# A change to a kernel

A Trainium2 kernel in raw Bass. Each change is traced through the code before it is run; then its result is given, and at the end why.

## The inputs

From the reference program:

~~~python
kernel_name = 'mk_adaln_d2_jaxref_r8_059e0f'
~~~

The reference program's inputs, by name, type and shape:

~~~text
L0_attn_x: float32 [1, 2048, 128]
L0_attn_norm_g: float32 [128]
L0_attn_norm_b: float32 [128]
L0_attn_qw: float32 [128, 128]
L0_attn_kw: float32 [128, 128]
L0_attn_vw: float32 [128, 128]
L0_attn_ow: float32 [128, 128]
L0_attn_ob: float32 [128]
L0_attn_ffn_norm_g: float32 [128]
L0_attn_ffn_norm_b: float32 [128]
L0_attn_w1: float32 [256, 128]
L0_attn_b1: float32 [256]
L0_attn_w2: float32 [128, 256]
L0_attn_b2: float32 [128]
L0_ffn_w_router: float32 [128, 8]
L0_ffn_w1: float32 [8, 128, 512]
L0_ffn_b1: float32 [8, 512]
L0_ffn_w2: float32 [8, 512, 128]
L0_ffn_b2: float32 [8, 128]
L0_c: float32 [1, 128]
L0_wmod: float32 [128, 768]
L1_attn_W_in: float32 [512, 128]
L1_attn_conv_w: float32 [256, 1, 4]
L1_attn_conv_b: float32 [256]
L1_attn_A_log: float32 [256, 16]
L1_attn_W_dt: float32 [256, 64]
L1_attn_b_dt: float32 [256]
L1_attn_W_B: float32 [16, 128]
L1_attn_W_C: float32 [16, 128]
L1_attn_W_out: float32 [128, 256]
L1_ffn_w_freq_real: float32 [128, 128]
L1_ffn_w_freq_imag: float32 [128, 128]
L1_ffn_bias: float32 [128]
L1_c: float32 [1, 128]
L1_wmod: float32 [128, 768]
~~~

## The kernel

This version passes the check below. Parts that the changes do not touch are left out, as marked.

~~~python
from contextlib import ExitStack
import numpy as np
import concourse.bass as bass
from concourse import mybir
ALU = mybir.AluOpType
ACT = mybir.ActivationFunctionType
AX = mybir.AxisListType
F32 = mybir.dt.float32
BF16 = mybir.dt.bfloat16
P = 128
T = 2048
D = 128
TC = 512
NC = T // TC
NJ = TC // P
HEADS = 16
DH = D // HEADS
E = 8
HID = 512
NK = HID // P
NS = 16
DI = 256
ND = DI // P
# ... lines 24 to 29 stand in the diff
def build(nc, a, out):
    ctx = ExitStack()
    with ctx:
        def sb(name, shape, dt=F32):
            return ctx.enter_context(nc.sbuf_tensor(name, shape, dt))
# ... lines 35 to 39 left out
        ident = sb("ident", [P, P])
        tie = sb("tie", [P, E, E])
        sel = sb("sel", [96, 2 * NS, P], BF16)
        w_router = sb("w_router", [P, E])
        w_e1 = sb("w_e1", [P, E, HID])
        w_e2 = sb("w_e2", [P, E * NK, P])
        b_e1 = sb("b_e1", [P, E * NK])
        b_e2 = sb("b_e2", [P, NJ, P])
        w_in = sb("w_in", [P, 4, P])
        w_dt = sb("w_dt", [P, ND, P])
        w_bc = sb("w_bc", [P, 96])
        w_out = sb("w_out", [P, ND, P])
        a_neg = sb("a_neg", [P, ND, NS])
# ... lines 53 to 57 left out
        X = sb("X", [P, NC * NJ, D])
# ... lines 59 to 64 left out
        wT = sb("wT", [P, P])
# ... lines 66 to 98 left out
        S = sbe("S", [P, DH, TC])
# ... lines 100 to 105 left out
        h2T = sb("h2T", [P, 2, TC])
        h3T = sb("h3T", [P, TC])
        h4T = sb("h4T", [P, TC])
        gel = sb("gel", [P, 2 * NK, TC])
        lg = sb("lg", [P, NJ, E])
        ex = sb("ex", [P, NJ, E])
        pr = sb("pr", [P, NJ, E])
        s4 = sb("s4", [P, 3, NJ])
        cmp_ = sb("cmp", [P, 2, NJ * E, E])
        rank = sb("rank", [P, NJ, E])
        dA = sb("dA", [P, 2 * 2 * ND, TC])
        UB = sb("UB", [P, ND, TC])
        Hs = sb("Hs", [P, 2 * ND, TC])
        Zev = sb("Zev", [P, 2 * ND, TC])
# ... lines 120 to 138 stand in the diff
        pT, pO, pH0, pH1, pY0, pY1, pB, pC = (ps(n) for n in ("pT", "pO", "pH0", "pH1", "pY0", "pY1", "pB", "pC"))
        pH = [pH0, pH1]
# ... lines 141 to 146 stand in the diff
            silu_c_ready mod_mm set_cb set_dve set_pool fr_mm fr_sb fft_mm exp_A
            ln_stats ln_rstd ln_xn ln_tr ln_evac
            gn_m gn_mm gn_v gn_r gn_ready xn_ready
# ... lines 150 to 210 stand in the diff
            xv = a["x"].rearrange("(c j p) d -> c p j d", c=NC, j=NJ)
            for c in range(NC):
                sp.dma_start(X[:, c * NJ:(c + 1) * NJ, :], xv[c]).then_inc(ld_x[c], 16)
                if c == 0:
                    sp.dma_start(ident[:, :], a["ident"]).then_inc(s["ld_small"], 16)
# ... lines 216 to 221 left out
            sp.dma_start(w_e1[:, :, :], a["w_e1"]).then_inc(s["ld_moe"], 16)
            sp.dma_start(w_e2[:, :, :], a["w_e2"]).then_inc(s["ld_moe"], 16)
            sp.dma_start(b_e1[:, :], a["b_e1"]).then_inc(s["ld_moe"], 16)
            sp.dma_start(b_e2[:, :, :], a["b_e2"]).then_inc(s["ld_moe"], 16)
# ... lines 226 to 229 left out
            for c in range(NC):
                sp.wait_ge(s["fft_x"], c + 1)
                sp.dma_start(ov[c], outb[:, c % 2, :, :]).then_inc(s[f"out_done{c % 2}"], 16)
            for p_ in range(2):
                sp.wait_ge(s[f"out_done{p_}"], 16 * (NC // 2))
        @block.gpsimd
        def _(pool):
            chain = [0]
            def link(ins):
                ins.then_inc(s["pool_chain"], 1)
                chain[0] += 1
                pool.wait_ge(s["pool_chain"], chain[0])
            L = [0]
            def ln():
                pool.wait_ge(s["ln_stats"], L[0] + 1)
                link(pool.tensor_scalar(ln_ve[:, :], ln_mv[:, :, 1], EPS, None, ALU.add))
                pool.tensor_tensor(ln_rs[:, :], ln_ve[:, :], mhalf[:, :], ALU.pow).then_inc(s["ln_rstd"], 1)
                L[0] += 1
            def gn(g):
                pool.wait_ge(s["gn_v"], g + 1)
                pool.tensor_tensor(gn_rs[:, :], gn_ve[:, :], mhalf[:, 0:1], ALU.pow).then_inc(s["gn_r"], 1)
            link(pool.memset(mhalf[:, :], -0.5))
# ... lines 252 to 257 stand in the diff
            pool.tensor_tensor(w_e2[:, :, :], w_e2[:, :, :], gb.to_broadcast([P, E * NK, P]), ALU.mult).then_inc(s["set_pool"], 1)
            pool.tensor_tensor(b_e2[:, :, :], b_e2[:, :, :], gb.to_broadcast([P, NJ, P]), ALU.mult).then_inc(s["set_pool"], 1)
# ... lines 260 to 284 stand in the diff
            L = [0]
            def link(ins):
                ins.then_inc(s["vec_chain"], 1)
                chain[0] += 1
                vec.wait_ge(s["vec_chain"], chain[0])
            def sig(ins, name, count):
                ins.then_inc(s[name], 1)
                vec.wait_ge(s[name], count)
            def ln_stats(c):
                Xc = X[:, c * NJ:(c + 1) * NJ, :]
# ... lines 295 to 299 left out
                ins.then_inc(s["ln_stats"], 1)
            def ln_apply(c):
                Xc = X[:, c * NJ:(c + 1) * NJ, :]
                vec.wait_ge(s["ln_stats"], L[0] + 1)
                vec.wait_ge(s["ln_rstd"], L[0] + 1)
                if L[0]:
                    vec.wait_ge(s["ln_tr"], L[0])
                for j in range(NJ):
                    vec.tensor_scalar(ln_x[:, j, :], Xc[:, j, :], ln_mv[:, j, 0:1], ln_rs[:, j:j + 1],
                                      ALU.subtract, ALU.mult).then_inc(s["ln_xn"], 1)
                L[0] += 1
            def gn(g, gamma, beta):
                link(vec.bn_aggr(gn_mv[:, :], gn_st[:, :, :].rearrange("p c k -> p (c k)")))
                vec.tensor_copy(gn_me[:, 0:1], gn_mv[:, 0:1])
                vec.scalar_tensor_tensor(gn_me[:, 1:2], gn_mv[:, 0:1], gn_mv[:, 0:1], gn_mv[:, 1:2],
                                         ALU.mult, ALU.add).then_inc(s["gn_m"], 1)
                vec.wait_ge(s["gn_mm"], g + 1)
                link(vec.tensor_copy(gn_g[:, :], pO[:, 0:2]))
                link(vec.scalar_tensor_tensor(gn_ve[:, :], gn_g[:, 0:1], gn_g[:, 0:1], gn_g[:, 1:2],
                                              ALU.mult, ALU.subtract))
                vec.tensor_scalar(gn_ve[:, :], gn_ve[:, :], -1.0, EPS, ALU.mult, ALU.add).then_inc(s["gn_v"], 1)
                vec.wait_ge(s["gn_r"], g + 1)
                link(vec.tensor_tensor(gn_sb[:, 0:1], gn_rs[:, :], col(gamma), ALU.mult))
                link(vec.scalar_tensor_tensor(gn_sb[:, 1:2], gn_g[:, 0:1], gn_sb[:, 0:1], col(beta),
                                              ALU.mult, ALU.subtract))
                vec.tensor_scalar(gn_sb[:, 1:2], gn_sb[:, 1:2], -1.0, None, ALU.mult).then_inc(s["gn_ready"], 1)
            vec.wait_ge(s["silu_c_ready"], 1)
            vec.tensor_copy(silu_cb[:, 0, :], silu_c[:, 0:1].to_broadcast([P, P])).then_inc(s["set_cb"], 1)
            vec.tensor_copy(silu_cb[:, 1, :], silu_c[:, 1:2].to_broadcast([P, P])).then_inc(s["set_cb"], 1)
            vec.memset(wts[:, :, :], 0.0)
            for l in range(2):
# ... lines 331 to 340 left out
                if l == 0:
                    link(ins)
                    vec.wait_ge(s["ld_small"], 16 * NSM)
                    vec.tensor_tensor(diag_ga[:, :], ident[:, :], gates[:, 0, :], ALU.mult).then_inc(s["set_dve"], 1)
# ... lines 345 to 357 left out
            for c in range(NC):
# ... lines 359 to 361 left out
                vec.tensor_scalar(rnm[:, 0:NJ], rnm[:, 0:NJ], float(1.0 / np.sqrt(DH)), None, ALU.mult).then_inc(s["att_r"], 1)
# ... lines 363 to 365 left out
                for i in range(DH):
# ... lines 367 to 374 left out
                    vec.tensor_tensor(ZA[:, i % 2, :], [pC, pT][i % 2][:, :], S[:, i, :], ALU.mult).then_inc(s["att_z"], 1)
# ... lines 376 to 381 left out
            def ffn_x1(c):
                vec.wait_ge(s["ffn_tok"], c + 1)
                Xc = X[:, c * NJ:(c + 1) * NJ, :]
                sig(vec.tensor_tensor(Xc, Xc, j4([pB, pC][c % 2][:, :]), ALU.add), "ffn_x1", c + 1)
            for c in range(NC):
# ... lines 387 to 389 left out
                vec.scalar_tensor_tensor(x3T[:, c % 2, :], pY[c % 2][:, :], col("b2"), hT[:, c, :], ALU.add,
                                         ALU.add).then_inc(s["ffn_x3"], 1)
# ... lines 392 to 394 left out
            def route(c):
# ... lines 396 to 401 left out
                vec.tensor_tensor(lg[:, :, :], logits, over(mx), ALU.subtract).then_inc(s["moe_lg"], 1)
# ... lines 403 to 408 left out
                for j in range(NJ):
                    rows = slice(j * E, (j + 1) * E)
                    others = pr[:, j:j + 1, :].to_broadcast([P, E, E])
                    vec.tensor_tensor(cmp_[:, 0, rows, :], others, mine[:, rows, :], ALU.is_gt)
                    link(vec.tensor_tensor(cmp_[:, 1, rows, :], others, mine[:, rows, :], ALU.is_equal))
                    link(vec.tensor_tensor(cmp_[:, 1, rows, :], cmp_[:, 1, rows, :], tie[:, :, :], ALU.mult))
                link(vec.tensor_tensor(cmp_[:, 0, :, :], cmp_[:, 0, :, :], cmp_[:, 1, :, :], ALU.add))
                link(vec.tensor_reduce(rank[:, :, :].rearrange("p j e -> p (j e)"), cmp_[:, 0, :, :], AX.X, ALU.add))
                sig(vec.scalar_tensor_tensor(wts[:, c % 2, 0:NJ * E], rank[:, :, :].rearrange("p j e -> p (j e)"), 2.0, flat,
                                             ALU.is_lt, ALU.mult), "moe_w", c + 1)
# ... lines 419 to 435 stand in the diff
                        if k == 0:
                            ins = vec.tensor_scalar(cv[:, d, :], xr[:, d, 0:TC], w, col(f"conv_b{d}"), ALU.mult, ALU.add)
                        else:
                            ins = vec.scalar_tensor_tensor(cv[:, d, :], xr[:, d, k:k + TC], w, cv[:, d, :], ALU.mult, ALU.add)
                    if k < TAPS - 1:
                        link(ins)
# ... lines 442 to 496 stand in the diff
                vec.wait_ge(s["fft_o"], c + 1)
                if c >= 2:
                    vec.wait_ge(s[f"out_done{c % 2}"], 16 * (c // 2))
                sig(vec.tensor_tensor(outb[:, c % 2, :, :], j4(pT[:, :]), XB[:, :, :], ALU.add), "fft_x", c + 1)
# ... lines 501 to 504 left out
            vec.tensor_scalar(a_neg[:, :, :], a_neg[:, :, :], -1.0, None, ALU.mult)
            vec.wait_ge(s["fft_mm"], 1)
            link(vec.scalar_tensor_tensor(w_fft[:, :], pH0[:, 0:P], 1.0 / D, gates[:, 3, :], ALU.mult, ALU.mult))
            vec.memset(xr[:, :, 0:TAPS - 1], 0.0).then_inc(s["mam_hist"], 1)
            for stage, c, *k in later_stages():
                if stage == "ln_stats":
# ... lines 511 to 525 stand in the diff
            L = [0]
            def link(ins):
                ins.then_inc(s["act_chain"], 1)
                chain[0] += 1
                act.wait_ge(s["act_chain"], chain[0])
            act.dma_start(w_mod[:, 0, :], a["w_mod0"]).then_inc(s["ld_small"], 16)
            act.dma_start(group_avg[:, :], a["group_avg"]).then_inc(s["ld_small"], 16)
            act.dma_start(bias_row[:, :], a["fft_bias"].to_broadcast([P, P])).then_inc(s["ld_small"], 16)
            act.dma_start(w_mod[:, 1, :], a["w_mod1"]).then_inc(s["ld_small"], 16)
            act.wait_ge(s["ld_small"], 16 * NSM)
            nc.scalar.activation(silu_c[:, :], cols[:, COL["c0"]:COL["c0"] + 2], ACT.Silu).then_inc(s["silu_c_ready"], 1)
            def ln(dest, m):
                act.wait_ge(s["ln_tr"], L[0] + 1)
                nc.scalar.activation(dest, pT[:, :], ACT.Identity, bias=mods[:, m:m + 1],
                                     scale=mods[:, m + 1:m + 2]).then_inc(s["ln_evac"], 1)
# ... lines 541 to 544 left out
            def xn_of(k, c):
# ... lines 546 to 550 left out
                nc.scalar.activation(xn[:, c % 2, :], hT[:, c, :], ACT.Identity, bias=gn_sb[:, 1:2],
                                     scale=gn_sb[:, 0:1]).then_inc(s["xn_ready"], 1)
            xn_of(0, 0)
            for c in range(NC):
                if c + 1 < NC:
                    xn_of(0, c + 1)
                for k in range(2):
                    act.wait_ge(s["att_qkv"], 3 * c + k + 1)
                    nc.scalar.activation(q2[:, k, :], pY[k][:, :], ACT.Square).then_inc(s["att_sq"], 1)
                act.wait_ge(s["att_ss"], c + 1)
                nc.scalar.activation(nrm[:, :], pC[:, 0:2 * NJ], ACT.Sqrt).then_inc(s["att_nr"], 1)
                act.wait_ge(s["att_rb"], c + 1)
                for k in range(2):
                    nc.scalar.copy(rb[:, k, :], pY[k][:, :]).then_inc(s["att_rbs"], 1)
            xn_of(1, 0)
            for c in range(NC):
                if c + 1 < NC:
                    xn_of(1, c + 1)
                for m in range(2):
# ... lines 570 to 572 left out
                    nc.scalar.activation(h1[:, 2 * (c % 2) + m, :], pH[m][:, :], ACT.Silu,
                                         bias=col(f"b1_{m}")).then_inc(s["ffn_silu"], 1)
            def route(c):
                act.wait_ge(s["moe_lg"], c + 1)
                nc.scalar.activation(ex[:, :, :], lg[:, :, :], ACT.Exp).then_inc(s["moe_ex"], 1)
# ... lines 578 to 658 stand in the diff
                L[0] += 1
            def gn(g):
                pe.wait_ge(s["gn_m"], g + 1)
                mm(pO[:, 0:2], group_avg[:, :], gn_me[:, :], start=True, stop=True).then_inc(s["gn_mm"], 1)
# ... lines 663 to 680 left out
            for c in range(NC):
# ... lines 682 to 685 left out
                for k, bank in enumerate((pY0, pY1, pB)):
                    mm(bank[:, :], w_qkv[:, k, :], x_, start=True, stop=True).then_inc(s["att_qkv"], 1)
# ... lines 688 to 699 left out
                def project(i):
                    n = DH * c + i
                    pe.wait_ge(s["att_z"], n)
                    mm(pO[:, :], w_o[:, :], ZA[:, (i - 1) % 2, :], start=(i == 1), stop=(i == DH)).then_inc(s["att_ow"], 1)
                for i in range(DH):
# ... lines 705 to 707 left out
                    mm(pH[i % 2][:, :], w_kq_rep[:, 0, i, :], x_, start=True, stop=True).then_inc(s["att_kb"], 1)
                    if n >= 2:
                        pe.wait_ge(s["att_z"], n - 1)
                    mm([pC, pT][i % 2][:, :], w_kq_rep[:, 1, i, :], x_, start=True, stop=True).then_inc(s["att_qb"], 1)
# ... lines 712 to 724 left out
            for c in range(NC):
                pe.wait_ge(s["xn_ready"], NC + c + 1)
                for m in range(2):
                    if c:
                        pe.wait_ge(s["ffn_silu"], 2 * c + m - 1)
                    mm(pH[m][:, :], w_f1[:, m, :], xn[:, c % 2, :], start=True, stop=True).then_inc(s["ffn_h"], 1)
# ... lines 731 to 740 left out
            pe.wait_ge(s["ffn_silu"], 2 * NC)
            for k in range(2):
                mm(pH[k][:, 0:P], w_freq[:, k, :], dft[:, 0, :], start=True, stop=False)
                mm(pH[k][:, 0:P], w_freq[:, 1 - k, :], dft[:, 1 + k, :], start=False, stop=True).then_inc(s["fr_mm"], 1)
            pe.wait_ge(s["fr_sb"], 2)
            mm(pH0[:, 0:P], g_freq[:, 0, :], dft[:, 0, :], start=True, stop=False)
            mm(pH0[:, 0:P], g_freq[:, 1, :], dft[:, 2, :], start=False, stop=True).then_inc(s["fft_mm"], 1)
            def route(c):
                pe.wait_ge(s["ln_evac"], L[0])
                if c == 0:
# ... lines 751 to 862 stand in the diff
    dft = np.stack([np.cos(turn), np.sin(turn), -np.sin(turn)], 1).astype(np.float32)
    group = (n[:, None] // DH == n[None, :] // DH).astype(np.float32) / DH
    tie = np.broadcast_to((np.arange(E)[None, :] < np.arange(E)[:, None]).astype(np.float32), (P, E, E))
    m = np.arange(96) % 32
    part_row = (m[:, None] == np.arange(2 * NS)[None, :]).astype(np.float32)
# ... lines 868 to 870 left out
def kernel(**inputs):
# ... lines 872 to 877 left out
    def rows(w, n):
        return w.reshape(n, P, -1).transpose(1, 0, 2)
# ... lines 880 to 892 left out
    w_dt = np.zeros((P, DI), np.float32)
    w_dt[:RANK] = v["L1_attn_W_dt"].T
    b_e2 = np.zeros((P, NJ, P), np.float32)
# ... lines 896 to 907 left out
        "w_in": tiles(v["L1_attn_W_in"].T, 4), "w_dt": tiles(w_dt, ND),
# ... lines 909 to 921 left out
~~~

## The check

Each version is built for the chip and then run in the instruction-level simulator with its race detector on. The run must end, and the outputs must be finite and agree with the reference within bounds. A version can fail by a data race, a semaphore race, a deadlock, NaN or inf, wrong values, a read of memory that it has not written, or a refusal by the build. The simulator fills memory that was never written with NaN and refuses most reads of bytes that still belong to an earlier tile.

## Change 1, to the kernel above

~~~diff
--- before.py
+++ after.py
@@ -24,6 +24,8 @@
 TAPS = 4
 RANK = 64
 EPS = 1e-5
+NP = NS // 2
+AHEAD = 12
 COLS = ["norm_g", "norm_b", "ob", "ffn_g", "ffn_b", "b1_0", "b1_1", "b2", "conv_b0", "conv_b1",
         "b_dt0", "b_dt1", "c0", "c1", "gamma"] + [f"conv_w{d}{k}" for d in range(ND) for k in range(TAPS)]
 COL = {n: i for i, n in enumerate(COLS)}
@@ -120,19 +122,19 @@
         Zod = sb("Zod", [P, ND, TC])
         ZS = sb("ZS", [P, 2 * ND, TC])
         Csb = sb("Csb", [P, 2, TC])
-        ab = Zev[:, 0:2, :]
-        exd = Zev[:, 2:4, :]
-        lnd = Zod
+        exd = sb("exd", [P, ND, TC])
+        lnd = sb("lnd", [P, ND, TC])
         y2 = sb("y2", [P, ND, TC])
         xr = sb("xr", [P, ND, TC + TAPS - 1])
         cv = sb("cv", [P, ND, TC])
-        gz = sb("gz", [P, ND, TC])
+        gz = sb("gz", [P, 2 * ND, TC])
         xc = sb("xc", [P, ND, TC])
-        dt = sb("dt", [P, ND, TC])
-        u = sb("u", [P, ND, TC])
+        dt = sb("dt", [P, 2 * ND, TC])
+        u = sb("u", [P, 2 * ND, TC])
+        BCf = sb("BCf", [96, TC])
         r1 = sb("r1", [96, TC])
         P1 = sb("P1", [96, TC], BF16)
-        ST = sb("ST", [96, TC], BF16)
+        ST = sb("ST", [96, 2, TC], BF16)
         HL = sb("HL", [P, ND, NS])
         outb = sb("outb", [P, 2, NJ, D])
         XB = sb("XB", [P, NJ, D])
@@ -141,6 +143,8 @@
         pY = [pY0, pY1]
         def j4(ap):
             return ap.rearrange("p (j d) -> p j d", j=NJ)
+        def half_of(t, c):
+            return t[:, ND * (c % 2):ND * (c % 2) + ND, :]
         def col(n):
             return cols[:, COL[n]:COL[n] + 1]
         names = """ld_small ld_attn ld_ffn ld_moe ld_mam
@@ -150,61 +154,34 @@
             att_qkv att_sq att_ss att_nr att_r att_rb att_rbs att_kb att_qb att_u att_z att_ow att_x2
             ffn_h ffn_silu ffn_o ffn_x3 ffn_tok ffn_x1
             moe_rt moe_lg moe_ex moe_w moe_wt moe_wts moe_bias moe_xb moe_h moe_g moe_g2 moe_acc
-            mam_hist mam_xz mam_xr mam_gz mam_dtp mam_bc mam_cv mam_xc mam_ab mam_r0 mam_ex mam_ln mam_dt mam_u
-            mam_st0 mam_r1 mam_st mam_Cs mam_zo mam_zs mam_bB mam_bC mam_ub mam_dA mam_sc mam_z mam_y mam_y2 mam_o mam_x
+            mam_hist mam_xz mam_xr mam_gz mam_dtp mam_bc mam_bcs mam_cv mam_xc mam_v mam_ab mam_ex mam_er mam_ln mam_dt mam_u
+            mam_st0 mam_st mam_Cs mam_zo mam_zs mam_bB mam_bC mam_ub mam_dA mam_sc mam_z mam_y mam_y2 mam_o mam_x
             fft_o fft_x vec_chain act_chain pool_chain out_done0 out_done1""".split()
         s = {n: sem(n) for n in names}
         ld_x = [sem(f"ld_x{c}") for c in range(NC)]
         NSM, NAT, NFF, NMO, NMA = 6, 3, 2, 5, 9
         block = ctx.enter_context(nc.Block())
         def later_stages():
-            def moe_prep(c):
-                return [("ln_stats", c), ("ln_apply", c, 0), ("route", c)]
-            yield from moe_prep(0)
-            yield ("weigh", 0)
-            for e in range(E):
-                yield ("expert", 0, e)
-                if e == E - 2:
-                    yield from moe_prep(1)
-            yield ("flush", 0)
-            yield ("weigh", 1)
-            yield ("ln_stats", 0)
-            yield ("ln_apply", 0, 1)
-            yield ("inner", 0)
-            for c in range(NC):
-                more = c + 1 < NC
-                def expert(e):
-                    return [("expert", c + 1, e)] if more else []
-                yield from expert(0)
-                if c:
-                    yield ("fft", c - 1)
-                yield ("conv", c)
-                yield from expert(1)
-                yield ("step", c)
-                yield from expert(2)
-                for k in range(NS // 2):
-                    yield ("pair", c, k)
-                    if k < 5:
-                        yield from expert(k + 3)
-                    if k == 5:
-                        yield from [("flush", c + 1)] if more else []
-                        if c + 2 < NC:
-                            yield ("ln_stats", c + 2)
-                            yield ("ln_apply", c + 2, 0)
-                    if k == 6:
-                        if c + 2 < NC:
-                            yield ("route", c + 2)
-                            yield ("weigh", c + 2)
-                        if more:
-                            yield ("ln_stats", c + 1)
-                            yield ("ln_apply", c + 1, 1)
-                yield ("gate", c)
-                yield ("project", c)
-                yield ("ln_stats", c)
-                if more:
-                    yield ("inner", c + 1)
-                yield ("ln_apply", c, 2)
-            yield ("fft", NC - 1)
+            def between(p, o):
+                c, at = p // NP, 2 * (p % NP) + o
+                head, tail, front = c + 2, c - 1, c + 1
+                if 0 <= tail:
+                    yield from {1: [("gate", tail)], 2: [("project", tail), ("ln_stats", tail)],
+                                3: [("ln_apply", tail, 2)], 4: [("fft", tail)]}.get(at, [])
+                if 0 < head < NC:
+                    yield from {4: [("ln_stats", head)], 5: [("ln_apply", head, 0)], 6: [("route", head)],
+                                7: [("weigh", head)]}.get(at, [])
+                if 0 <= front < NC:
+                    yield from {10: [("ln_stats", front)], 11: [("ln_apply", front, 1)],
+                                12: [("x_part", front), ("rows", front)], 13: [("dt_part", front), ("z_part", front)],
+                                14: [("step", front)]}.get(at, [])
+            yield from [("ln_stats", 0), ("ln_apply", 0, 0), ("route", 0), ("weigh", 0)]
+            for p in range(-AHEAD, NC * NP):
+                for o in range(2):
+                    yield ("half", p, o)
+                    yield from between(p, o)
+            yield from [("total", NC * NP - 1), ("gate", NC - 1), ("project", NC - 1), ("ln_stats", NC - 1),
+                        ("ln_apply", NC - 1, 2), ("fft", NC - 1)]
         @block.sync
         def _(sp):
             sp.dma_start(cols[:, :], a["cols"]).then_inc(s["ld_small"], 16)
@@ -252,6 +229,7 @@
             pool.memset(ones[:, :], 1.0).then_inc(s["set_pool"], 1)
             for c in range(NC):
                 ln()
+            gn(0)
             pool.wait_ge(s["ld_moe"], 16 * NMO)
             pool.wait_ge(s["set_dve"], 1)
             gb = gates[:, 1:2, :]
@@ -260,25 +238,36 @@
             pool.wait_ge(s["ld_mam"], 16 * NMA)
             pool.tensor_tensor(w_out[:, :, :], w_out[:, :, :], gates[:, 2:3, :].to_broadcast([P, ND, P]), ALU.mult).then_inc(s["set_pool"], 1)
             pool.tensor_copy(sel[:, :, :], part_row[:, :, None].to_broadcast([96, 2 * NS, P])).then_inc(s["set_pool"], 1)
-            gn(0)
             gn(1)
             for stage, c, *k in later_stages():
                 if stage == "ln_stats":
                     ln()
-                elif stage == "pair":
-                    n = NS // 2 * c + k[0]
-                    pool.wait_ge(s["mam_Cs"], n + 1)
-                    if n:
-                        pool.wait_ge(s["mam_zs"], n)
-                    pool.wait_ge(s["mam_sc"], 2 * n + 2)
-                    pool.tensor_tensor(Zod[:, :, :], Hs[:, 2:4, :], Csb[:, n % 2:n % 2 + 1, :].to_broadcast([P, ND, TC]),
+                elif stage == "half" and c >= 0 and k[0] == 1:
+                    p = c
+                    pool.wait_ge(s["mam_Cs"], p + 1)
+                    if p:
+                        pool.wait_ge(s["mam_zs"], p)
+                    pool.wait_ge(s["mam_sc"], 2 * p + 2)
+                    pool.tensor_tensor(Zod[:, :, :], Hs[:, 2:4, :], Csb[:, p % 2:p % 2 + 1, :].to_broadcast([P, ND, TC]),
                                        ALU.mult).then_inc(s["mam_zo"], 1)
-                    pool.wait_ge(s["mam_zo"], n + 1)
-                    pool.wait_ge(s["mam_z"], n + 1)
-                    if n >= 2:
-                        pool.wait_ge(s["mam_y"], n - 1)
-                    h = slice(2 * (n % 2), 2 * (n % 2) + 2)
+                    pool.wait_ge(s["mam_zo"], p + 1)
+                    pool.wait_ge(s["mam_z"], p + 1)
+                    if p >= 2:
+                        pool.wait_ge(s["mam_y"], p - 1)
+                    h = slice(2 * (p % 2), 2 * (p % 2) + 2)
                     pool.tensor_tensor(ZS[:, h, :], Zev[:, h, :], Zod[:, :, :], ALU.add).then_inc(s["mam_zs"], 1)
+                elif stage == "dt_part":
+                    st = ST[:, c % 2, :]
+                    pool.wait_ge(s["mam_st0"], c + 1)
+                    link(pool.tensor_tensor(r1[:, :], BCf[:, :], st, ALU.subtract))
+                    pool.tensor_copy(P1[:, :], r1[:, :])
+                    link(pool.tensor_copy(st[32:64, :], r1[32:64, :]))
+                    pool.tensor_tensor(st[64:96, :], r1[64:96, :], P1[64:96, :], ALU.subtract).then_inc(s["mam_st"], 1)
+                elif stage == "step":
+                    pool.wait_ge(s["mam_ex"], c + 1)
+                    pool.wait_ge(s["mam_xc"], 2 * c + 2)
+                    link(pool.tensor_scalar(cv[:, :, :], exd[:, :, :], 1.0, -1.0, ALU.add, ALU.add))
+                    pool.tensor_tensor(cv[:, :, :], exd[:, :, :], cv[:, :, :], ALU.subtract).then_inc(s["mam_er"], 1)
         @block.vector
         def _(vec):
             chain = [0]
@@ -419,17 +408,19 @@
             def weigh(c):
                 vec.wait_ge(s["moe_bias"], c + 1)
                 Xc = X[:, c * NJ:(c + 1) * NJ, :]
-                sig(vec.tensor_tensor(Xc, Xc, j4(pO[:, :]), ALU.add), "moe_xb", c + 1)
-            def moe_acc(c, e):
-                n = E * c + e
-                vec.wait_ge(s["moe_g2"], NK * (n + 1))
+                sig(vec.tensor_tensor(Xc, Xc, j4(pT[:, :]), ALU.add), "moe_xb", c + 1)
+            def moe_acc(g):
+                c, e = divmod(g, E)
+                vec.wait_ge(s["moe_g2"], NK * (g + 1))
                 for j in range(NJ):
                     Xj = X[:, c * NJ + j, :]
                     ins = vec.scalar_tensor_tensor(Xj, pO[:, j * P:(j + 1) * P], wts[:, c % 2, j * E + e:j * E + e + 1], Xj,
                                                    ALU.mult, ALU.add)
-                sig(ins, "moe_acc", n + 1)
+                sig(ins, "moe_acc", g + 1)
             def conv(c):
                 vec.wait_ge(s["mam_xr"], 2 * c + 2)
+                if c:
+                    vec.wait_ge(s["mam_er"], c)
                 for k in range(TAPS):
                     for d in range(ND):
                         w = col(f"conv_w{d}{k}")
@@ -442,55 +433,50 @@
                 sig(ins, "mam_cv", c + 1)
                 if c + 1 < NC:
                     vec.tensor_copy(xr[:, :, 0:TAPS - 1], xr[:, :, TC:TC + TAPS - 1]).then_inc(s["mam_hist"], 1)
-                vec.wait_ge(s["mam_st0"], c + 1)
-                sig(vec.tensor_tensor(r1[:, :], pB[0:96, :], ST[:, :], ALU.subtract), "mam_r1", c + 1)
-                vec.tensor_copy(P1[:, :], r1[:, :])
-                link(vec.tensor_copy(ST[32:64, :], r1[32:64, :]))
-                vec.tensor_tensor(ST[64:96, :], r1[64:96, :], P1[64:96, :], ALU.subtract).then_inc(s["mam_st"], 1)
-                vec.wait_ge(s["mam_ab"], 2 * c + 2)
+            def step(c):
+                d_ = half_of(dt, c)
+                vec.wait_ge(s["mam_er"], c + 1)
+                link(vec.scalar_tensor_tensor(d_, d_, 0.0, cv[:, :, :], ALU.max, ALU.add))
+                vec.wait_ge(s["mam_ln"], c + 1)
+                sig(vec.tensor_tensor(d_, d_, lnd[:, :, :], ALU.add), "mam_dt", c + 1)
+                sig(vec.tensor_tensor(half_of(u, c), d_, xc[:, :, :], ALU.mult), "mam_u", c + 1)
+            def half(p, o):
+                c, k = divmod(p, NP)
+                m = 2 * p + o
+                n = 2 * k + o
+                if p >= 0:
+                    vec.wait_ge(s["mam_bB"], m + 1)
+                    sig(vec.tensor_tensor(UB[:, :, :], half_of(u, c), pB[:, None, :].to_broadcast([P, ND, TC]), ALU.mult),
+                        "mam_ub", m + 1)
+                if o == 0 and 0 <= p + AHEAD - 2 < NC * E:
+                    moe_acc(p + AHEAD - 2)
+                if p < 0:
+                    return
+                vec.wait_ge(s["mam_dA"], 2 * ND * (p + 1))
+                if o and p:
+                    vec.wait_ge(s["mam_zo"], p)
                 for d in range(ND):
-                    link(vec.tensor_scalar(dt[:, d, :], pY[d][:, :], col(f"b_dt{d}"), 0.0, ALU.add, ALU.max))
-            def step(c):
-                vec.wait_ge(s["mam_ex"], c + 1)
-                vec.wait_ge(s["mam_xc"], 2 * c + 2)
-                link(vec.tensor_scalar(cv[:, :, :], exd, 1.0, -1.0, ALU.add, ALU.add))
-                link(vec.tensor_tensor(cv[:, :, :], exd, cv[:, :, :], ALU.subtract))
-                link(vec.tensor_tensor(dt[:, :, :], dt[:, :, :], cv[:, :, :], ALU.add))
-                vec.wait_ge(s["mam_ln"], c + 1)
-                sig(vec.tensor_tensor(dt[:, :, :], dt[:, :, :], lnd[:, :, :], ALU.add), "mam_dt", c + 1)
-                sig(vec.tensor_tensor(u[:, :, :], dt[:, :, :], xc[:, :, :], ALU.mult), "mam_u", c + 1)
-            def pair(c, k):
-                p_ = NS // 2 * c + k
-                for o in range(2):
-                    n = 2 * k + o
-                    m = NS * c + n
-                    vec.wait_ge(s["mam_bB"], m + 1)
-                    sig(vec.tensor_tensor(UB[:, :, :], u[:, :, :], pB[:, None, :].to_broadcast([P, ND, TC]), ALU.mult),
-                        "mam_ub", m + 1)
-                    vec.wait_ge(s["mam_dA"], 2 * ND * (p_ + 1))
-                    if o and p_:
-                        vec.wait_ge(s["mam_zo"], p_)
-                    for d in range(ND):
-                        r = 2 * o + d
-                        ins = vec.tensor_tensor_scan(Hs[:, r, :], dA[:, 4 * (p_ % 2) + r, :], UB[:, d, :],
-                                                     HL[:, d, n:n + 1] if c else 0.0, ALU.mult, ALU.add)
-                    sig(ins, "mam_sc", m + 1)
+                    r = 2 * o + d
+                    ins = vec.tensor_tensor_scan(Hs[:, r, :], dA[:, 4 * (p % 2) + r, :], UB[:, d, :],
+                                                 HL[:, d, n:n + 1] if c else 0.0, ALU.mult, ALU.add)
+                sig(ins, "mam_sc", m + 1)
+                if c + 1 < NC:
                     vec.tensor_copy(HL[:, :, n:n + 1], Hs[:, 2 * o:2 * o + 2, TC - 1:TC])
-                    if o == 0:
-                        vec.wait_ge(s["mam_bC"], m + 1)
-                        if p_ >= 2:
-                            vec.wait_ge(s["mam_zs"], p_ - 1)
-                        z = Zev[:, 2 * (p_ % 2):2 * (p_ % 2) + 2, :]
-                        sig(vec.tensor_tensor(z, Hs[:, 0:2, :], pC[:, None, :].to_broadcast([P, ND, TC]), ALU.mult),
-                            "mam_z", p_ + 1)
+                if o == 0:
+                    vec.wait_ge(s["mam_bC"], m + 1)
+                    if p >= 2:
+                        vec.wait_ge(s["mam_zs"], p - 1)
+                    z = Zev[:, 2 * (p % 2):2 * (p % 2) + 2, :]
+                    sig(vec.tensor_tensor(z, Hs[:, 0:2, :], pC[:, None, :].to_broadcast([P, ND, TC]), ALU.mult),
+                        "mam_z", p + 1)
             def gate(c):
                 vec.wait_ge(s["mam_y"], NS // 2 * (c + 1))
                 for d in range(ND):
-                    vec.tensor_tensor(y2[:, d, :], pY[d][:, :], gz[:, d, :], ALU.mult).then_inc(s["mam_y2"], 1)
+                    vec.tensor_tensor(y2[:, d, :], pY[d][:, :], half_of(gz, c)[:, d, :], ALU.mult).then_inc(s["mam_y2"], 1)
             def project(c):
                 vec.wait_ge(s["mam_o"], c + 1)
                 Xc = X[:, c * NJ:(c + 1) * NJ, :]
-                sig(vec.tensor_tensor(Xc, Xc, j4(pB[:, :]), ALU.add), "mam_x", c + 1)
+                sig(vec.tensor_tensor(Xc, Xc, j4(pT[:, :]), ALU.add), "mam_x", c + 1)
             def fft(c):
                 Xc = X[:, c * NJ:(c + 1) * NJ, :]
                 link(vec.tensor_tensor(XB[:, :, :], Xc, bias_row[:, None, :].to_broadcast([P, NJ, D]), ALU.add))
@@ -511,15 +497,13 @@
                     ln_stats(c)
                 elif stage == "ln_apply":
                     ln_apply(c)
-                elif stage == "expert" and k[0]:
-                    moe_acc(c, k[0] - 1)
-                elif stage == "flush":
-                    moe_acc(c, E - 1)
-                elif stage in ("route", "weigh", "conv", "step", "gate", "project", "fft"):
-                    {"route": route, "weigh": weigh, "conv": conv, "step": step, "gate": gate,
-                     "project": project, "fft": fft}[stage](c)
-                elif stage == "pair":
-                    pair(c, k[0])
+                elif stage == "half":
+                    half(c, *k)
+                elif stage == "dt_part":
+                    conv(c)
+                elif stage in ("route", "weigh", "step", "gate", "project", "fft"):
+                    {"route": route, "weigh": weigh, "step": step, "gate": gate, "project": project,
+                     "fft": fft}[stage](c)
         @block.scalar
         def _(act):
             chain = [0]
@@ -578,81 +562,92 @@
             def weigh(c):
                 act.wait_ge(s["moe_wt"], c + 1)
                 nc.scalar.copy(wT[:, :], pT[:, P:2 * P]).then_inc(s["moe_wts"], 1)
-            def expert(c, e):
-                for k in range(NK):
-                    n = NK * (E * c + e) + k
+            def x_part(c):
+                act.wait_ge(s["mam_hist"], c + 1)
+                for d in range(ND):
+                    act.wait_ge(s["mam_xz"], 4 * c + d + 1)
+                    nc.scalar.copy(xr[:, d, TAPS - 1:TC + TAPS - 1], pH[d][:, :]).then_inc(s["mam_xr"], 1)
+            def rows(c):
+                act.wait_ge(s["mam_bc"], c + 1)
+                if c:
+                    act.wait_ge(s["mam_st"], c)
+                nc.scalar.copy(BCf[:, :], pT[0:96, :]).then_inc(s["mam_bcs"], 1)
+                act.wait_ge(s["mam_bcs"], c + 1)
+                nc.scalar.copy(ST[:, c % 2, :], BCf[:, :]).then_inc(s["mam_st0"], 1)
+            def dt_part(c):
+                v_ = half_of(dt, c)
+                for d in range(ND):
+                    act.wait_ge(s["mam_dtp"], 2 * c + d + 1)
+                    nc.scalar.activation(v_[:, d, :], pH[d][:, :], ACT.Identity,
+                                         bias=col(f"b_dt{d}")).then_inc(s["mam_v"], 1)
+            def z_part(c):
+                for d in range(ND):
+                    act.wait_ge(s["mam_xz"], 4 * c + 3 + d)
+                    nc.scalar.activation(half_of(gz, c)[:, d, :], pH[d][:, :], ACT.Silu).then_inc(s["mam_gz"], 1)
+                act.wait_ge(s["mam_cv"], c + 1)
+                for d in range(ND):
+                    nc.scalar.activation(xc[:, d, :], cv[:, d, :], ACT.Silu).then_inc(s["mam_xc"], 1)
+                act.wait_ge(s["mam_v"], 2 * c + 2)
+                nc.scalar.activation(exd[:, :, :], half_of(dt, c), ACT.Abs).then_inc(s["mam_ab"], 1)
+            def step(c):
+                act.wait_ge(s["mam_ab"], c + 1)
+                nc.scalar.activation(exd[:, :, :], exd[:, :, :], ACT.Exp, scale=-1.0).then_inc(s["mam_ex"], 1)
+                act.wait_ge(s["mam_ex"], c + 1)
+                nc.scalar.activation(lnd[:, :, :], exd[:, :, :], ACT.Ln, bias=1.0).then_inc(s["mam_ln"], 1)
+            def hidden(g, ks):
+                for k in ks:
+                    n = NK * g + k
+                    e = g % E
                     act.wait_ge(s["moe_h"], n + 1)
                     if n >= 2 * NK:
                         act.wait_ge(s["moe_g2"], n - 2 * NK + 1)
                     nc.scalar.activation(gel[:, n % (2 * NK), :], pH[n % 2][:, :], ACT.Gelu_apprx_tanh,
                                          bias=b_e1[:, NK * e + k:NK * e + k + 1]).then_inc(s["moe_g"], 1)
-            def inner(c):
-                act.wait_ge(s["mam_hist"], c + 1)
-                for d in range(ND):
-                    act.wait_ge(s["mam_xz"], 4 * c + d + 1)
-                    nc.scalar.copy(xr[:, d, TAPS - 1:TC + TAPS - 1], pY[d][:, :]).then_inc(s["mam_xr"], 1)
-                if c:
-                    act.wait_ge(s["mam_y2"], 2 * c)
-                for d in range(ND):
-                    act.wait_ge(s["mam_xz"], 4 * c + 3 + d)
-                    nc.scalar.activation(gz[:, d, :], [pB, pC][d][:, :], ACT.Silu).then_inc(s["mam_gz"], 1)
-            def conv(c):
-                act.wait_ge(s["mam_bc"], c + 1)
-                nc.scalar.copy(ST[:, :], pB[0:96, :]).then_inc(s["mam_st0"], 1)
-                for d in range(ND):
-                    act.wait_ge(s["mam_dtp"], 2 * c + d + 1)
-                    nc.scalar.activation(ab[:, d, :], pY[d][:, :], ACT.Abs, bias=col(f"b_dt{d}")).then_inc(s["mam_ab"], 1)
-                for d in range(ND):
-                    act.wait_ge(s["mam_cv"], c + 1)
-                    nc.scalar.activation(xc[:, d, :], cv[:, d, :], ACT.Silu).then_inc(s["mam_xc"], 1)
-                act.wait_ge(s["mam_ab"], 2 * c + 2)
-                nc.scalar.activation(exd, ab, ACT.Exp, scale=-1.0).then_inc(s["mam_ex"], 1)
-                act.wait_ge(s["mam_ex"], c + 1)
-                nc.scalar.activation(lnd[:, :, :], exd, ACT.Ln, bias=1.0).then_inc(s["mam_ln"], 1)
-            def decays(c, k):
-                p_ = NS // 2 * c + k
+            def decays(p):
+                c, k = divmod(p, NP)
                 if k == 0:
                     act.wait_ge(s["mam_dt"], c + 1)
-                if p_ >= 2:
-                    act.wait_ge(s["mam_sc"], 2 * (p_ - 1))
+                if p >= 2:
+                    act.wait_ge(s["mam_sc"], 2 * (p - 1))
                 for r in range(4):
-                    act_n = 2 * k + r // 2
-                    nc.scalar.activation(dA[:, 4 * (p_ % 2) + r, :], dt[:, r % 2, :], ACT.Exp,
-                                         scale=a_neg[:, r % 2, act_n:act_n + 1]).then_inc(s["mam_dA"], 1)
-            def pair(c, k):
-                p_ = NS // 2 * c + k
-                act.wait_ge(s["mam_bC"], 2 * p_ + 2)
-                if p_ >= 2:
-                    act.wait_ge(s["mam_zo"], p_ - 1)
-                nc.scalar.copy(Csb[:, p_ % 2, :], pC[:, :]).then_inc(s["mam_Cs"], 1)
+                    n = 2 * k + r // 2
+                    nc.scalar.activation(dA[:, 4 * (p % 2) + r, :], half_of(dt, c)[:, r % 2, :], ACT.Exp,
+                                         scale=a_neg[:, r % 2, n:n + 1]).then_inc(s["mam_dA"], 1)
+            def odd_row(p):
+                act.wait_ge(s["mam_bC"], 2 * p + 2)
+                if p >= 2:
+                    act.wait_ge(s["mam_zo"], p - 1)
+                nc.scalar.copy(Csb[:, p % 2, :], pC[:, :]).then_inc(s["mam_Cs"], 1)
+            def half(p, o):
+                if p + AHEAD < NC * E:
+                    hidden(p + AHEAD, (2 * o, 2 * o + 1))
+                if o == 0 and p >= 0:
+                    odd_row(p)
+                if o == 1 and 0 <= p + 1 < NC * NP:
+                    decays(p + 1)
             act.wait_ge(s["ld_mam"], 16 * NMA)
             nc.scalar.activation(a_neg[:, :, :], a_neg[:, :, :], ACT.Exp).then_inc(s["exp_A"], 1)
             for stage, c, *k in later_stages():
                 if stage == "ln_apply":
                     ln([h2T[:, c % 2, :], h3T[:, :], h4T[:, :]][k[0]], 2 + 2 * k[0])
-                elif stage in ("route", "weigh", "inner", "conv"):
-                    {"route": route, "weigh": weigh, "inner": inner, "conv": conv}[stage](c)
-                elif stage == "step":
-                    decays(c, 0)
-                elif stage == "pair":
-                    if k[0] + 1 < NS // 2:
-                        decays(c, k[0] + 1)
-                    pair(c, k[0])
-                elif stage == "expert":
-                    expert(c, k[0])
+                elif stage == "half":
+                    half(c, *k)
+                elif stage in ("route", "weigh", "x_part", "rows", "dt_part", "z_part", "step"):
+                    {"route": route, "weigh": weigh, "x_part": x_part, "rows": rows, "dt_part": dt_part,
+                     "z_part": z_part, "step": step}[stage](c)
         @block.tensor
         def _(pe):
             mm = nc.tensor.matmul
             L = [0]
             L3 = [0]
-            busy = [None]
+            held = {}
+            def use(bank, free, count):
+                if bank in held:
+                    pe.wait_ge(s[held[bank][0]], held[bank][1])
+                held[bank] = (free, count)
             def ln():
-                if busy[0]:
-                    pe.wait_ge(s[busy[0][0]], busy[0][1])
-                    busy[0] = None
+                use("pT", "ln_evac", L[0] + 1)
                 pe.wait_ge(s["ln_xn"], NJ * (L[0] + 1))
-                if L[0]:
-                    pe.wait_ge(s["ln_evac"], L[0])
                 for j in range(NJ):
                     ins = nc.tensor.transpose(pT[:, j * P:(j + 1) * P], ln_x[:, j, :], ident[:, :])
                 ins.then_inc(s["ln_tr"], 1)
@@ -751,112 +746,110 @@
                     pe.wait_ge(s["set_pool"], 5)
                     pe.wait_ge(s["ld_moe"], 16 * NMO)
                 h = h2T[:, c % 2, :]
+                use("pT", "moe_w", c + 1)
                 for j in range(NJ):
                     ins = mm(pT[:, j * E:(j + 1) * E], h[:, j * P:(j + 1) * P], w_router[:, :], start=True, stop=True)
                 ins.then_inc(s["moe_rt"], 1)
-                pe.wait_ge(s["moe_w"], c + 1)
+                use("pT", "moe_wts", c + 1)
                 nc.tensor.transpose(pT[:, P:2 * P], wts[:, c % 2, :], ident[:, :]).then_inc(s["moe_wt"], 1)
-                busy[0] = ("moe_wts", c + 1)
             def weigh(c):
-                pe.wait_ge(s["moe_wts"], c + 1)
-                if c:
-                    pe.wait_ge(s["moe_acc"], E * c)
-                for j in range(NJ):
-                    ins = mm(pO[:, j * P:(j + 1) * P], wT[:, :], b_e2[:, j, :], start=True, stop=True)
+                use("pT", "moe_xb", c + 1)
+                for j in range(NJ):
+                    ins = mm(pT[:, j * P:(j + 1) * P], wT[:, :], b_e2[:, j, :], start=True, stop=True)
                 ins.then_inc(s["moe_bias"], 1)
-            def up(c, e, k):
-                n = NK * (E * c + e) + k
-                if n >= 2:
-                    pe.wait_ge(s["moe_g"], n - 1)
-                mm(pH[n % 2][:, :], w_e1[:, e, k * P:(k + 1) * P], h2T[:, c % 2, :],
+            def up(g, k):
+                n = NK * g + k
+                use(n % 2, "moe_g", n + 1)
+                mm(pH[n % 2][:, :], w_e1[:, g % E, k * P:(k + 1) * P], h2T[:, g // E % 2, :],
                    start=True, stop=True).then_inc(s["moe_h"], 1)
-            def down(c, e, k):
-                n = NK * (E * c + e) + k
-                if k == 0:
-                    if e == 0:
-                        pe.wait_ge(s["moe_xb"], c + 1)
-                    else:
-                        pe.wait_ge(s["moe_acc"], E * c + e)
+            def down(g, k):
+                n = NK * g + k
+                if k == 0 and g:
+                    pe.wait_ge(s["moe_acc"], g)
                 pe.wait_ge(s["moe_g"], n + 1)
                 for j in range(NJ):
-                    ins = mm(pO[:, j * P:(j + 1) * P], gel[:, n % (2 * NK), j * P:(j + 1) * P], w_e2[:, NK * e + k, :],
+                    ins = mm(pO[:, j * P:(j + 1) * P], gel[:, n % (2 * NK), j * P:(j + 1) * P], w_e2[:, NK * (g % E) + k, :],
                              start=(k == 0 and j == 0), stop=(k == NK - 1 and j == NJ - 1), skip_group_check=True)
                 ins.then_inc(s["moe_g2"], 1)
-            def expert(c, e):
-                up(c, e, 0)
-                for k in range(NK):
-                    if k + 1 < NK:
-                        up(c, e, k + 1)
-                    if e:
-                        down(c, e - 1, k)
-            def inner(c):
+            def half(p, o):
+                g = p + AHEAD
+                if g < NC * E:
+                    up(g, 2 * o)
+                    up(g, 2 * o + 1)
+                if o == 0 and p >= 0:
+                    row_b(2 * p + 1)
+                if o == 1 and 0 <= p + 1 < NC * NP:
+                    row_b(2 * p + 2)
+                    row_c(2 * p + 2)
+                if 0 < g <= NC * E:
+                    down(g - 1, 2 * o)
+                if o == 0 and p > 0:
+                    total(p - 1)
+                if o == 0 and p >= 0:
+                    row_c(2 * p + 1)
+                if 0 < g <= NC * E:
+                    down(g - 1, 2 * o + 1)
+            def x_part(c):
                 pe.wait_ge(s["ln_evac"], L3[0])
-                if c:
-                    pe.wait_ge(s["mam_y2"], 2 * c)
-                    pe.wait_ge(s["mam_x"], c)
-                    pe.wait_ge(s["mam_Cs"], NS // 2 * c)
-                for m, bank in enumerate((pY0, pY1, pB, pC)):
-                    mm(bank[:, :], w_in[:, m, :], h3T[:, :], start=True, stop=True).then_inc(s["mam_xz"], 1)
-            def conv(c):
-                pe.wait_ge(s["mam_gz"], 2 * c + 1)
-                mm(pB[0:96, :], w_bc[:, :], h3T[:, :], start=True, stop=True).then_inc(s["mam_bc"], 1)
                 for d in range(ND):
-                    pe.wait_ge(s["mam_xr"], 2 * c + d + 1)
-                    mm(pY[d][:, :], w_dt[:, d, :], h3T[:, :], start=True, stop=True).then_inc(s["mam_dtp"], 1)
-            def rows(c, n):
-                m = NS * c + n
+                    use(d, "mam_xr", 2 * c + d + 1)
+                    mm(pH[d][:, :], w_in[:, d, :], h3T[:, :], start=True, stop=True).then_inc(s["mam_xz"], 1)
+            def rows(c):
+                use("pT", "mam_bcs", c + 1)
+                mm(pT[0:96, :], w_bc[:, :], h3T[:, :], start=True, stop=True).then_inc(s["mam_bc"], 1)
+            def dt_part(c):
+                for d in range(ND):
+                    use(d, "mam_v", 2 * c + d + 1)
+                    mm(pH[d][:, :], w_dt[:, d, :], h3T[:, :], start=True, stop=True).then_inc(s["mam_dtp"], 1)
+            def z_part(c):
+                for d in range(ND):
+                    use(d, "mam_gz", 2 * c + d + 1)
+                    mm(pH[d][:, :], w_in[:, ND + d, :], h3T[:, :], start=True, stop=True).then_inc(s["mam_xz"], 1)
+            def row_b(m):
+                c, n = divmod(m, NS)
                 if n == 0:
                     pe.wait_ge(s["mam_st"], c + 1)
-                    pe.wait_ge(s["mam_gz"], 2 * c + 2)
                 if m:
                     pe.wait_ge(s["mam_ub"], m)
-                mm(pB[:, :], sel[:, n, :], ST[:, :], start=True, stop=True).then_inc(s["mam_bB"], 1)
+                mm(pB[:, :], sel[:, n, :], ST[:, c % 2, :], start=True, stop=True).then_inc(s["mam_bB"], 1)
+            def row_c(m):
+                c, n = divmod(m, NS)
                 if n % 2:
                     pe.wait_ge(s["mam_z"], (m + 1) // 2)
                 elif m:
                     pe.wait_ge(s["mam_Cs"], m // 2)
-                mm(pC[:, :], sel[:, NS + n, :], ST[:, :], start=True, stop=True).then_inc(s["mam_bC"], 1)
-            def total(c, k):
-                p_ = NS // 2 * c + k
-                if k == 0:
-                    pe.wait_ge(s["mam_u"], c + 1)
-                pe.wait_ge(s["mam_zs"], p_ + 1)
+                mm(pC[:, :], sel[:, NS + n, :], ST[:, c % 2, :], start=True, stop=True).then_inc(s["mam_bC"], 1)
+            def total(p):
+                c, k = divmod(p, NP)
+                if k == 0 and c:
+                    pe.wait_ge(s["mam_y2"], 2 * c)
+                pe.wait_ge(s["mam_zs"], p + 1)
                 for d in range(ND):
-                    ins = mm(pY[d][:, :], ident[:, :], ZS[:, 2 * (p_ % 2) + d, :], start=(k == 0), stop=(k == NS // 2 - 1))
+                    ins = mm(pY[d][:, :], ident[:, :], ZS[:, 2 * (p % 2) + d, :], start=(k == 0), stop=(k == NP - 1))
                 ins.then_inc(s["mam_y"], 1)
             def project(c):
                 pe.wait_ge(s["mam_y2"], 2 * c + 2)
+                use("pT", "mam_x", c + 1)
                 for j in range(NJ):
                     for d in range(ND):
-                        ins = mm(pB[:, j * P:(j + 1) * P], y2[:, d, j * P:(j + 1) * P], w_out[:, d, :],
+                        ins = mm(pT[:, j * P:(j + 1) * P], y2[:, d, j * P:(j + 1) * P], w_out[:, d, :],
                                  start=(d == 0), stop=(d == 1))
                 ins.then_inc(s["mam_o"], 1)
             def fft(c):
-                pe.wait_ge(s["ln_evac"], L[0])
+                use("pT", "fft_x", c + 1)
                 for j in range(NJ):
                     ins = mm(pT[:, j * P:(j + 1) * P], h4T[:, j * P:(j + 1) * P], w_fft[:, :], start=True, stop=True)
                 ins.then_inc(s["fft_o"], 1)
-                busy[0] = ("fft_x", c + 1)
             for stage, c, *k in later_stages():
                 if stage == "ln_apply":
                     ln()
                     if k[0] == 1:
                         L3[0] = L[0]
-                elif stage == "expert":
-                    expert(c, k[0])
-                elif stage == "flush":
-                    for j in range(NK):
-                        down(c, E - 1, j)
-                elif stage == "pair":
-                    rows(c, 2 * k[0])
-                    rows(c, 2 * k[0] + 1)
-                    if k[0]:
-                        total(c, k[0] - 1)
-                elif stage == "gate":
-                    total(c, NS // 2 - 1)
-                elif stage in ("route", "weigh", "inner", "conv", "project", "fft"):
-                    {"route": route, "weigh": weigh, "inner": inner, "conv": conv, "project": project,
-                     "fft": fft}[stage](c)
+                elif stage == "half":
+                    half(c, *k)
+                elif stage in ("route", "weigh", "x_part", "rows", "dt_part", "z_part", "total", "project", "fft"):
+                    {"route": route, "weigh": weigh, "x_part": x_part, "rows": rows, "dt_part": dt_part,
+                     "z_part": z_part, "total": total, "project": project, "fft": fft}[stage](c)
 def constants():
     n = np.arange(D)
     turn = 2 * np.pi * (np.outer(n, n) % D) / D
~~~

### Trace

1. Hunks in order.
- Constants: `NP` = 8, `AHEAD` = 12.
- SBUF: `exd`, `lnd` get their own tensors; `gz`, `dt`, `u`, `ST` are doubled; `BCf` is new; `ab` goes.
- `half_of` picks rows 0:2 or 2:4 by `c % 2`.
- Semaphores: `mam_bcs`, `mam_v`, `mam_er` added; `mam_r0`, `mam_r1` dropped.
- `later_stages`: halves `(p, o)` for p = -12..31, with head, tail and front stages between.
- Pool: `gn(0)` moves up; the `ST` split and the `cv` rounding term arrive from DVE.
- DVE: `weigh` and `project` read `pT`; `moe_acc(g)`; `step` and `half` rewritten.
- ACT: `x_part`, `rows`, `dt_part`, `z_part`, `step`, `hidden`, `decays`, `odd_row`.
- PE: `use()` tracks `pT`, `pH0`, `pH1`; the Mamba projections move to those banks.

2. Space. Growth per partition: `exd` 4096, `lnd` 4096, `gz`, `dt`, `u` 4096 each, `BCf` 2048, `ST` 1024, total 23,552 bytes. Does it fit? The allocations of lines 35-39, 53-57, 59-64, 66-98 and 100-105 are left out, so no total can be formed. This stays open.

3. Schedule. p = -12..-9 gives c = -2, at = 8..15, head 0, front -1: nothing between. p = -8..-1 gives c = -1: head 1 at 4..7, front 0 at 10..14. Expert g = p + 12. g = 8 needs `h2T` of chunk 1 at p = -4 (at 8); `route(1)` ran at 6 and waited `ln_evac`. g = 16 falls at p = 4, again at 8. `moe_acc(p + 10)` runs for g = 0..31 at p = -10..21. Chunk 0 ends with g = 7 at p = -3, at 10, before `ln_stats(0)` of the front; chunk 3 ends at p = 21, at 10 of c = 2. `wts[:, c % 2]` is overwritten at 6; chunk c's last reader ran at 10 one cycle earlier, under `sig`. `h3T` is rewritten at 11 after `ln_tr`, behind PE waits on `mam_gz` of the previous chunk.

4. `pH` banks. `up(g,k)` waits the previous holder: `moe_g` n-1, or `mam_xr`, `mam_gz`. After `half(-2,0)`, PE `x_part(0)` waits `moe_g` for n = 40, 41, which ACT `hidden(10,(0,1))` gives. `dt_part` then `z_part` chain through `mam_v`. `mam_xz`: x gives 4c+1, 4c+2, z gives 4c+3, 4c+4, as ACT waits. The first `up` has an empty `held`; the earlier reader is `w_fft` on DVE, linked before `ln_stats(0)`, and PE's `ln` waits `ln_xn` after it.

5. `pT`. Holders chain `ln_evac`, `moe_w`, `moe_wts`, `moe_xb`, `mam_bcs`, `mam_x`, `fft_x`. At 4, `fft(tail)` precedes head `ln_stats` on DVE, so `fft_x` arrives before the `ln` at 5 needs it. `ln` lost `pe.wait_ge(s["ln_evac"], L[0])`; each `use` waits the prior holder, so the chain restores it. The lines reading the router logits (396-401) are left out.

6. `pO`. `down(g,0)` waits `moe_acc >= g`. `down(g-1,0)` sits in `half(p,0)` and needs `moe_acc(p+10)`, issued in DVE's same half; that needs `moe_g2 >= 4(p+11)`, finished in PE's `half(p-1,1)`. For p ≥ 0 DVE first waits `mam_bB >= 2p+1`, from `row_b(2p)` in `half(p-1,1)`. `down(0,0)` lost its `moe_xb` wait; `weigh` no longer touches `pO`. `start` only on k = 0, j = 0 is the idiom of the Trainium skill, PSUM — Partial Sum Buffer: one first matmul in the bank, other groups on disjoint columns.

7. Cycle test at p = 0. PE `half(-1,1)`: `row_b(0)` waits `mam_st >= 1`; Pool `dt_part(0)` stands at 13 and needs `mam_st0` from ACT `rows(0)` at 12. `row_c(0)` has no wait; prior `pC` readers in `ffn_x1` precede on DVE. ACT `half(-1,1)`: `decays(0)` waits `mam_dt >= 1`, from DVE `step(0)` at 14, which needs `mam_er` and `mam_ln`, both at 14. PE `half(0,0)`: `row_b(1)` waits `mam_ub >= 1`, `down(11,0)` waits `moe_acc >= 11`, `row_c(1)` waits `mam_z >= 1`; DVE gives all three in `half(0,0)`, needing `mam_dA >= 4` and `mam_bC >= 1`. ACT `odd_row(0)` waits `mam_bC >= 2`, behind `hidden`, whose `up`s came first. No cycle forms.

8. Middle and end. p = 8: `total(7)` gives `mam_y` = 8 in `half(8,0)`; `gate(0)` at 1 waits 8; `total(8)` at p = 9 waits `mam_y2 >= 2`. `total(p-1)` waits `mam_zs >= p`; Pool's step for p-1 needs `mam_Cs >= p`, `mam_sc >= 2p`, `mam_y >= p-2`, all earlier. p = 20: g = 32, only `down(31,·)` runs. p = 31: no `row_b(64)`; `total(31)` follows the loop, and `gate(3)` waits 32.

9. `cv`, `exd`, `lnd`, `xc`, `dt`, `gz`. `conv(c)` waits `mam_er >= c`, but DVE `step(c-1)` reads `cv` later, in `link(vec.scalar_tensor_tensor(d_, d_, 0.0, cv...))`; the link closes it. Pool writes `cv` after `mam_xc >= 2c+2`. ACT's Abs into `exd` follows `mam_cv >= c+1`, behind `mam_er >= c` and `mam_ln`. `xc` and `lnd` writes follow the same wait, behind `mam_u` under `sig`. Does DVE's in-place `d_` race ACT's Abs read? `mam_er` follows `mam_ex`, which follows `mam_ab`. `dt` half c % 2 rewrite against `decays` of chunk c-2: `mam_dtp` lies behind PE waits on `mam_z`, behind `mam_dA`. `gz` rewrite follows `total`'s `mam_y2` wait.

10. `BCf`, `ST`, `r1`, `P1`. ACT `rows(c)` waits `mam_st >= c` before rewriting `BCf`; `ST` half readers of chunk c-2 finished behind `mam_Cs`. On Pool, `link` orders `r1`. `tensor_copy(P1, r1)` carries no increment; the next copy's `link` follows. The Trainium skill, GPSIMD Engine Reference, says core k serves its own 16 partitions of each instruction and completion needs all eight cores; `P1[64:96]` is read by the cores that wrote it. Operands are SBUF only, both starting at partition 64. Whether the builder takes Pool slices at partitions 32 and 64 with a bf16 output, the Trainium skill does not say.

11. `HL` and `xr`. The `HL` copy is read a chunk later, many `sig`s on. `mam_hist` gets 1 from the memset and one per `conv`; `x_part(c)` waits c+1.

12. Moved `gn(0)` waits `gn_v >= 1`, then Pool waits `set_dve >= 1`. DVE's `set_dve` comes from its setup; lines 345-357 are left out. `gn_v` needs `gn_mm`, from PE lines 663-680, also unseen. If those waited on `set_pool >= 2` a cycle would form; no printed line shows one. `set_pool` counts are unchanged.

13. Values. softplus is max(v,0) + rounding term + ln(1 + exp(-|v|)), as before. `ST` is now cut from an fp32 copy of the same rows.

14. Forecast. No printed line yields a race, cycle or wrong value. The open points are space (step 2) and Pool legality (step 10), both refusals. The riskiest new access is `cv` shared by three engines, closed by `vec.wait_ge(s["mam_er"], c)` and `pool.wait_ge(s["mam_xc"], 2 * c + 2)`. A pass is expected.

Verdict before the run: it passes the check (chance of passing: 57 in 100).

### Result

The version failed with a data race.

~~~text
RaceCondition: Serialization hazard (Pool instruction with Q7 core 2 reading SBUF partitions 32-47 then Pool instruction with Q7 core 0 reading SBUF partitions 32-47): the earlier instruction is Pool instruction #29 and engine Pool is only synchronized with Pool instructions through #28 when the current instruction issues; two Q7 cores both reading, or both writing, the same 16 SBUF partitions at the same time can corrupt data and hang the Pool engine (seen on trn2 hardware). Make the Pool engine wait for the earlier instruction's completion before it issues the current one.
Earlier instruction:
I-134 :  PL TensorCopy wait:S[pool_chain]>=9 out=[dt.bfloat16@P1_set:[[512, 96], [1, 512]]] in=[dt.float32@r1_set:[[512, 96], [1, 512]]] 
Current instruction:
I-135 :  PL TensorCopy out=[dt.bfloat16@ST_set+32768:[[1024, 32], [1, 512]]] in=[dt.float32@r1_set+16384:[[512, 32], [1, 512]]]  update:S[pool_chain]++1
~~~

## Trying a fix

Pool counts its Q7 cores from an operand's start partition. `pool.tensor_copy(P1[:, :], r1[:, :])`, Pool instruction #29, starts at 0, so core 2 reads `r1` partitions 32-47. The next copy, from `r1[32:64, :]`, starts at 32, so core 0 reads those partitions. The P1 copy has no `link`; Pool is synchronized only through #28. The slip came when change 1 moved the `ST` split to Pool in `dt_part`; the `link` on the second copy is too late for this pair. The same slip ends `dt_part`: the subtract lets cores 0 and 1 read partitions 64-95, and Pool's `step` reads `exd` there with cores 4 and 5, with no wait covering `mam_st`. A repair can supply completion waits after both instructions; `mam_st` already counts the second.

~~~diff
--- before.py
+++ after.py
@@ -261,7 +261,8 @@
                     pool.wait_ge(s["mam_st0"], c + 1)
                     link(pool.tensor_tensor(r1[:, :], BCf[:, :], st, ALU.subtract))
-                    pool.tensor_copy(P1[:, :], r1[:, :])
+                    link(pool.tensor_copy(P1[:, :], r1[:, :]))
                     link(pool.tensor_copy(st[32:64, :], r1[32:64, :]))
                     pool.tensor_tensor(st[64:96, :], r1[64:96, :], P1[64:96, :], ALU.subtract).then_inc(s["mam_st"], 1)
+                    pool.wait_ge(s["mam_st"], c + 1)
                 elif stage == "step":
                     pool.wait_ge(s["mam_ex"], c + 1)
~~~

Every change of start partition on Pool now has a completion wait before it: 0 to 32, 32 to 64, and 64 back to 0. `link` keeps its own count, and `mam_st` reaches c + 1 by the instruction just before its wait, so neither wait can deadlock. No space is added. The build accepted the kernel, which settles fit and Pool slices. The remaining risk is a later race or a wrong value that the first message hid, so a pass is likely but not certain. Chance of passing: 80 in 100.

The patched version passed the check.

The patched version passed the check; it was not run on a chip. `link` on the P1 copy cures the reported pair at the price of the overlap of the first two copies, and the rest of change 1 stays. The wait on `mam_st` stands where the code shows a second pair of the same kind, but no run tested either hunk alone, so the need for that wait rests on the code and not on a run.

## Why change 1 failed

The rule that decides the case comes from the message: two Q7 cores must not both read, or both write, the same 16 SBUF partitions at the same time. The Trainium skill, GPSIMD Engine Reference, says that consecutive Pool instructions are no barrier between cores.

The earlier passing kernel ran the same two copies on `vec`, also without a link between them; no Q7 cores are involved there.

The message reports corruption and hangs on trn2 hardware.

The trace in hindsight. Step 10 stood on the line and closed it wrongly: "`tensor_copy(P1, r1)` carries no increment; the next copy's `link` follows." That link waits only after the next copy has issued, so it orders nothing between the two. The step then assumed a fixed core-to-partition map and tested only read-after-write: "`P1[64:96]` is read by the cores that wrote it." The cores are counted from the operand's start partition, so cores 4 and 5 wrote those partitions and cores 0 and 1 read them. That read is ordered all the same, by the `link` on the copy in between.

The printed code showed two unordered Pool neighbours on `r1` with different start partitions, 0 and 32, newly moved from `vec`. That warranted leaving a race open. Step 14 is false where it says that no printed line yields a race. It named `cv` as riskiest and treated the Pool slices only as a possible refusal. Both refusals that it left open, space and Pool legality, proved empty: the failing version was built and ran up to the race. The trace also missed the return from start partition 64 to 0 between the end of `dt_part` and Pool's `step`, where the patched version adds a wait. Step 11 counts one `mam_hist` too many: `conv` gives one only where `c + 1 < NC`, which leaves every wait of `x_part` satisfied.

To carry over. When a sequence moves from the Vector engine to Pool, check every two Pool instructions, neighbours or not, that both read or both write the same 16 SBUF partitions from different start partitions, even in different tensors: a completion wait that covers the first, or an explicit drain, must stand before the second one issues. A read of what a different core wrote needs such a wait or drain too.
